# A change to a kernel

A Trainium2 kernel in raw Bass. Each change is traced through the code before it is run; then its result is given, and at the end why.

## The inputs

From the reference program:

~~~python
kernel_name = 'mk_seq_preln_d2_jaxref_r8_2521b6'
~~~

The reference program's inputs, by name, type and shape:

~~~text
L0_attn_x: float32 [2, 1024, 128]
L0_attn_w_qkv: float32 [384, 128]
L0_attn_w_proj: float32 [128, 128]
L0_attn_b_proj: float32 [128]
L0_attn_w_dwc: float32 [128, 3]
L0_attn_b_dwc: float32 [128]
L0_ffn_router_w: float32 [8, 128]
L0_ffn_w1: float32 [8, 128, 512]
L0_ffn_w2: float32 [8, 512, 128]
L1_attn_Wa: float32 [128, 128]
L1_attn_Wx: float32 [128, 128]
L1_attn_ba: float32 [128]
L1_attn_bx: float32 [128]
L1_attn_Lam: float32 [128]
L1_ffn_router_scale: float32 [128]
L1_ffn_router_w: float32 [128, 8]
L1_ffn_gating_w: float32 [8, 2, 256, 128]
L1_ffn_linear_w: float32 [8, 256, 128]
L1_ffn_per_expert_scale: float32 [8]
~~~

## The kernel

This version passes the check below. Parts that the changes do not touch are left out, as marked.

~~~python
import concourse.bass as bass
from concourse import mybir
from contextlib import ExitStack
BATCH, SEQ, CH = 2, 1024, 128
TOKENS = BATCH * SEQ
P = 128
TILES = TOKENS // P
TG = 4
GROUPS = TILES // TG
GT = TG * P
BT = TILES // BATCH
BG = GROUPS // BATCH
HEADS = 16
HD = CH // HEADS
FOCUS_EPS = 1e-6
LN_EPS = 1e-5
RMS_EPS = 1e-6
EXPERTS, TOP = 8, 2
HID0, HID1 = 512, 256
SLOT_TILES = TOKENS * TOP // P + EXPERTS - 1
PEEL, STEPS = 3, 6
ROUNDS = (SLOT_TILES - PEEL - 1) // STEPS
LAST = PEEL + ROUNDS * STEPS
EARLY = -((EXPERTS * (P - 1) - BT * P * TOP) // P)
assert PEEL + STEPS <= EARLY
SEGMENTS = 2 * EXPERTS
REG = TOKENS + P
DUMP = EXPERTS * REG
DUMP_TILES = SLOT_TILES - TOKENS * TOP // P + 1
XROWS = DUMP + DUMP_TILES * P
XW = CH + 2
NO_ROW = 1 << 20
CHUNK = 1024
WCOLS = EXPERTS * (HID0 + HID0 + 2 * HID1 + HID1)
CHUNKS = WCOLS // CHUNK
LOW_POOL = 5
CHUNKS0 = EXPERTS * 2 * HID0 // CHUNK
WRES = EXPERTS * 2 * HID0
UP_COLS = EXPERTS * 512
C_DWC, C_BDWC, C_BA, C_BX, C_LAM, C_RS, C_R0, C_R1, C_END = 0, 3, 4, 5, 6, 7, 8, 16, 24
def two_layers(nc, x, wqkv, wproj, cols, rows, wpack, wa, wx, out, upto=99):
    f32, f32r, i32, u32 = mybir.dt.float32, mybir.dt.float32r, mybir.dt.int32, mybir.dt.uint32
    ALU, ACT, AX = mybir.AluOpType, mybir.ActivationFunctionType, mybir.AxisListType
# ... lines 44 to 47 left out
    ys_d = [nc.dram_tensor(f"expert_out{l}", [TOP * TOKENS, CH], f32).ap() for l in range(2)]
    ctx = ExitStack()
    with ctx:
        def sb(name, shape, dt=f32):
            return ctx.enter_context(nc.sbuf_tensor(name, shape, dt))
        def sem(name):
            return ctx.enter_context(nc.semaphore(name))
        X = sb("X", [P, TILES, CH])
        XN = sb("XN", [P, TILES, CH])
        XNT = sb("XNT", [P, GROUPS, GT])
        BQ = sb("BQ", [P, 2, GROUPS, GT])
# ... lines 59 to 66 stand in the diff
        WP = sb("WP", [P, CH])
        WK = sb("WK", [P, 3, CH])
        WA = sb("WA", [P, CH])
        WX = sb("WX", [P, CH])
        COLS = sb("COLS", [P, C_END])
# ... lines 72 to 83 left out
        SBASE = sb("SBASE", [P, SEGMENTS + 1])
        ESTEP = sb("ESTEP", [P, SEGMENTS])
        SOFF = sb("SOFF", [P, 2, SEGMENTS + 1])
        SLEN = sb("SLEN", [P, 2, SEGMENTS])
        SEND = sb("SEND", [P, 2, SEGMENTS + 1])
        SROW = sb("SROW", [P, 2, SEGMENTS + 1])
        SDIF = sb("SDIF", [P, 2, SEGMENTS])
        JIDX = sb("JIDX", [P, SLOT_TILES])
# ... lines 92 to 96 left out
        EPSC = sb("EPSC", [P, 1])
        ST = sb("ST", [P, 4, TILES, 6])
        MV = sb("MV", [P, 4, TILES, 2])
        VE = sb("VE", [P, 5, TILES])
        RSTD = sb("RSTD", [P, 5, TILES])
        ALAM = sb("ALAM", [P, 1])
        RSC = sb("RSC", [P, EXPERTS])
        RMS = sb("RMS", [P, TILES])
        LG = sb("LG", [P, 2, TILES, EXPERTS])
        V8 = sb("V8", [P, 2, TILES, 8])
        I8 = sb("I8", [P, 2, TILES, 8], u32)
        IF = sb("IF", [P, 2, TILES, TOP])
        OH = sb("OH", [P, 2, TILES, TOP, EXPERTS])
        M = sb("M", [P, 2, BATCH, EXPERTS, BT])
        MC = sb("MC", [P, 2, BATCH, EXPERTS, BT])
        EX = sb("EX", [P, 2, TILES, 8])
        PR = sb("PR", [P, 2, TILES, 8])
        SP8 = sb("SP8", [P, 2, BT, EXPERTS])
        SPP = sb("SPP", [P, 2, BT, TOP, EXPERTS])
        SPS = sb("SPS", [P, 2, BT, TOP, EXPERTS])
        WARM = sb("WARM", [P, 2])
# ... lines 118 to 128 stand in the diff
        XH = [sb(f"XH{i}", [P, P], f32r) for i in range(3)]
        XL = [sb(f"XL{i}", [P, P], f32r) for i in range(3)]
        H = [xn[:, i * HID0:(i + 1) * HID0] for i in range(3)]
        G0 = [xnt[:, 512 + i * HID1:512 + (i + 1) * HID1] for i in range(3)]
        HH = [sb(f"HH{i}", [P, HID0], f32r) for i in range(3)]
        HL = [sb(f"HL{i}", [P, HID0], f32r) for i in range(3)]
        YS = [xnt[:, 1280 + i * CH:1280 + (i + 1) * CH] for i in range(3)]
        bank = [ctx.enter_context(nc.psum_tensor(f"bank{i}", [P, 512], f32)) for i in range(8)]
        Q, K = BQ[:, 0], BQ[:, 1]
        v_bank = [bank[3], bank[7]] * 2
# ... lines 139 to 146 stand in the diff
                at += low * UP_COLS
                return W[:, at:at + CHUNK]
            pairs = W[:, 2 * at:2 * (at + CHUNK)].rearrange("p (n two c) -> p n two c", two=2, c=CH)
            return pairs[:, :, low, :]
# ... lines 151 to 155 left out
        names = """x0 x1 x2 x3 wqkv wproj small wawx const dest wraw0 wraw1 whi wlo dumped out
          xnT_ps xnT q k v rq rk q2 k2 q3 k3 s3 r3 vr kv kvb
          num rden ot oT_ps o proj xb x1a bias_ps bias wk bd rsc alam
# ... lines 159 to 161 left out
        for n in """stats aggr ve rstd norm xs0 xs1 xs2 xt xh xl h1 gel h ht hh hl y ys yo0 yo1 yo2
              meta sent yrow ylo ysfree""".split():
            s[n] = sem("s_" + n)
        for l in range(2):
            for n in """nT_ps nT logit_ps lg exps ex sel rank_ps slot row copy scat0 scat1 rows padrow pads table
              mse rms sum
              yl0 yl1 yl2 yl3 res chain""".split():
# ... lines 169 to 177 left out
        def pipeline(engine, step):
# ... lines 179 to 183 left out
            for c in range(LAST, SLOT_TILES):
                step(c, None)
        def sp_ffn(sp, l):
            B, RB = l * SLOT_TILES, l * 16 * (SLOT_TILES // 3)
            sp.wait_ge(s[f"rows_{l}"], 1)
            sp.wait_ge(s[f"scat0_{l}"], 16 * BT * TOP)
# ... lines 190 to 201 left out
            sp.wait_ge(s[f"scat1_{l}"], 16 * BT * TOP)
# ... lines 203 to 208 left out
            for u in range(3):
                sp.wait_ge(s[f"yo{u}"], RB + 16 * (SLOT_TILES // 3))
# ... lines 211 to 217 left out
        def _(sp):
# ... lines 219 to 246 left out
            done = {1: "x1a", 2: "x1a", 3: "res_0", 4: "xc"}.get(upto, "res_1")
            for g in range(GROUPS):
                sp.wait_ge(s[done], g + 1)
                sp.dma_start(out_v[:, g * TG:(g + 1) * TG, :], X[:, g * TG:(g + 1) * TG, :]
                             ).then_inc(s["out"], 16)
            sp.wait_ge(s["out"], 16 * GROUPS)
        def pool_rstd(pool, l, g):
            sl = slice(g * TG, (g + 1) * TG)
            pool.wait_ge(s["ve"], l * GROUPS + g + 1)
# ... lines 256 to 285 left out
        def pool_sum(pool, l, g):
            pool.wait_ge(s[f"yl{g}_{l}"], 16 * TOP)
            nc.gpsimd.tensor_tensor(Q[:, g], Q[:, g], K[:, g], ALU.add).then_inc(s[f"sum_{l}"], 1)
        @block.gpsimd
        def _(pool):
            g_ = nc.gpsimd
# ... lines 292 to 303 left out
            const(g_.memset(PAD[:, :], 0.0))
            const(g_.affine_select(out=IDENT[:, :], in_=IDENT[:, :], compare_op=ALU.not_equal, fill=1.0,
                                   base=0, pattern=[[-1, P]], channel_multiplier=1), False)
            const(g_.affine_select(out=NLOWER[:, :], in_=NLOWER[:, :], compare_op=ALU.is_ge, fill=0.0,
                                   base=0, pattern=[[-1, P]], channel_multiplier=1), False)
            const(g_.memset(RESET[:, :, 0:1], 0.0), False)
            hm = HEADM[:, :].rearrange("p (h d) -> p h d", d=HD)
            const(g_.affine_select(out=hm, in_=hm, compare_op=ALU.is_ge, fill=0.0,
                                   base=0, pattern=[[-HD, HEADS], [0, HD]], channel_multiplier=1))
            const(g_.affine_select(out=hm, in_=hm, compare_op=ALU.is_ge, fill=0.0,
                                   base=HD - 1, pattern=[[HD, HEADS], [0, HD]], channel_multiplier=-1), False)
            const(g_.memset(PAD[:, CH:CH + 1], float(NO_ROW)), False)
            for b in range(BATCH):
                const(g_.memset(O[:, b, 0:1], 0.0), False)
                const(g_.memset(O[:, b, SEQ + 1:SEQ + 2], 0.0), False)
            const(g_.memset(EPSC[:, :], FOCUS_EPS), False)
            const(g_.iota(IOTA8[:, :], pattern=[[1, EXPERTS]], base=0, channel_multiplier=0,
                          allow_small_or_imprecise_dtypes=True), False)
            const(g_.iota(SBASE[:, 0:SEGMENTS].rearrange("p (a e) -> p a e", a=2),
                          pattern=[[0, 2], [REG, EXPERTS]], base=0, channel_multiplier=0,
                          allow_small_or_imprecise_dtypes=True), False)
            const(g_.memset(SBASE[:, SEGMENTS:], float(DUMP)), False)
            const(g_.memset(ESTEP[:, :], 1.0), False)
            const(g_.memset(SOFF[:, :, :], 0.0), False)
            const(g_.memset(SEND[:, :, 0:1], 0.0))
            const(g_.memset(ESTEP[:, EXPERTS - 1:EXPERTS], float(1 - EXPERTS)), False)
            const(g_.memset(ESTEP[:, SEGMENTS - 1:], 0.0), False)
            const(g_.iota(EBASE[:, :], pattern=[[REG, EXPERTS]], base=0, channel_multiplier=0,
                          allow_small_or_imprecise_dtypes=True), False)
            const(g_.iota(JIDX[:, :], pattern=[[1, SLOT_TILES]], base=0, channel_multiplier=0,
                          allow_small_or_imprecise_dtypes=True))
            assert c[0] == NC_TOTAL, c[0]
            for g in range(GROUPS):
                pool_rstd(pool, 0, g)
            wl = [0]
            def low(n, end=LOW_POOL):
                for _ in range(n):
                    k = wl[0]
                    if k >= end:
                        return
                    wl[0] += 1
                    pool.wait_ge(s["whi"], k + 1)
# ... lines 346 to 366 stand in the diff
                pool_rstd(pool, 1, 2)
                pool_rstd(pool, 1, 3)
                pool_scatter(pool, 0, 0, range(2, BT))
                pool_scatter(pool, 0, 1, range(BT))
            if upto >= 3:
                pool_ffn(pool, 0)
                if upto == 3:
                    for g in range(GROUPS):
                        pool_sum(pool, 0, g)
            if upto >= 4:
# ... lines 377 to 381 left out
                def gated_in(g):
                    pool.wait_ge(s["i"], g + 1)
                    g_.tensor_tensor(K[:, g], K[:, g], XNT[:, g], ALU.mult).then_inc(s["ix"], 1)
                gated_in(0)
                gated_in(1)
            if upto == 4:
                gated_in(2)
                gated_in(3)
            if upto >= 5:
# ... lines 391 to 403 left out
                for g in range(GROUPS):
                    pool_sum(pool, 1, g)
        def act_copy(act, dst, src, sm):
            nc.scalar.activation(dst, src, ACT.Copy).then_inc(s[sm], 1)
# ... lines 408 to 410 left out
        def act_second(act, l, b):
            sl = slice(b * BT, (b + 1) * BT)
            act.wait_ge(s["norm"], (2 * l + 1) * TILES + BT * (b + 1))
# ... lines 414 to 418 left out
        def act_ffn(act, l):
# ... lines 420 to 431 left out
            def high(c, i):
                act.wait_ge(s["ht"], tile(c, i) + (B + 1))
                act_copy(act, HH[c % 3][:, 0:F], bank[4 + c % 2][:, 0:F], "hh")
# ... lines 435 to 439 left out
            def step(c, i):
                if c + 1 < SLOT_TILES:
# ... lines 442 to 445 left out
                if c >= 1:
                    high(c - 1, i)
            first(0, None)
            pipeline(act, step)
            weigh_low(SLOT_TILES - 3, None)
            high(SLOT_TILES - 1, None)
            weigh_low(SLOT_TILES - 2, None)
            weigh_low(SLOT_TILES - 1, None)
        @block.scalar
        def _(act):
            a_ = nc.scalar
# ... lines 457 to 462 left out
            def high(n, end=CHUNKS0):
                for _ in range(n):
                    k = wh[0]
                    if k >= end:
                        return
                    wh[0] += 1
                    act.wait_ge(s[f"wraw{k % 2}"], 16 * (k // 2 + 1))
                    act_copy(act, part(k, 0), chunk(k), "whi")
            act.wait_ge(s["bias_ps"], 1)
            act_copy(act, BIAS[:, :], bank[7][:, 0:CH + EXPERTS], "bias")
            def turned(g):
                act.wait_ge(s["xnT_ps"], g + 1)
                act_copy(act, XNT[:, g], bank[g % 2][:, :], "xnT")
# ... lines 476 to 517 stand in the diff
                act_second(act, 0, 1)
                act_exps(act, 0, 1)
                a_.activation(WARM[:, 0:1], EPSC[:, :], ACT.Gelu)
            if upto >= 3:
                act_ffn(act, 0)
            if upto >= 4:
                act.wait_ge(s["y"], SLOT_TILES)
                high(2, CHUNKS)
                act.wait_ge(s["small"], 32)
                a_.activation(ALAM[:, :], COLS[:, C_LAM:C_LAM + 1], ACT.Sigmoid).then_inc(s["alam"], 1)
                def turned_in(g):
                    act.wait_ge(s["t3_ps"], g + 1)
                    act_copy(act, XNT[:, g], bank[g % 2][:, :], "t3")
                def gates(g):
                    act.wait_ge(s["res_0"], g + 1)
                    act.wait_ge(s["r_ps"], g + 1)
                    a_.activation(Q[:, g], bank[2 + g % 2][:, :], ACT.Sigmoid,
                                  bias=COLS[:, C_BA:C_BA + 1]).then_inc(s["r"], 1)
                    act.wait_ge(s["i_ps"], g + 1)
                    a_.activation(K[:, g], bank[4 + g % 2][:, :], ACT.Sigmoid,
                                  bias=COLS[:, C_BX:C_BX + 1]).then_inc(s["i"], 1)
                def decay(groups):
                    for g in groups:
                        act.wait_ge(s["r"], g + 1)
                        a_.activation(Q[:, g], Q[:, g], ACT.Exp, scale=-float(np.log(8.0))).then_inc(s["e"], 1)
                def scale_in(groups):
                    for g in groups:
                        act.wait_ge(s["t2"], g + 1)
                        a_.activation(XN[:, g * TG:(g + 1) * TG], XN[:, g * TG:(g + 1) * TG],
                                      ACT.Sqrt, scale=-1.0, bias=ONES[:, 0:1]).then_inc(s["sq"], 1)
# ... lines 548 to 575 left out
        def transposes(pe, dst, src, g, ln, sm_out):
            for t in range(TG):
                if ln is not None:
                    pe.wait_ge(s["norm"], ln * TILES + g * TG + t + 1)
                last = nc.tensor.transpose(dst[:, t * P:(t + 1) * P], src(t), IDENT[:, :])
            last.then_inc(s[sm_out], 1)
        def pe_turn(pe, l, g):
            if l == 1 and g >= 2:
                pe.wait_ge(s["nT_1"], g - 1)
            transposes(pe, turn_bank[l][g], lambda t: PB[:, 0, g * TG + t, 0:CH], g, 2 * l + 1, f"nT_ps_{l}")
        def pe_logits(pe, l, b):
            if l == 1:
                pe.wait_ge(s["rsc"], 1)
            rw = COLS[:, C_R0:C_R0 + EXPERTS] if l == 0 else RSC[:, :]
            for g in range(b * BG, (b + 1) * BG):
                pe.wait_ge(s[f"nT_{l}"], g + 1)
                for t in range(TG):
                    at = ((g % BG) * TG + t) * EXPERTS
                    last = nc.tensor.matmul(logit_bank[l][b][:, at:at + EXPERTS], XNT[:, g, t * P:(t + 1) * P],
                                            rw, start=True, stop=True)
            last.then_inc(s[f"logit_ps_{l}"], 1)
        def pe_rank(pe, l, b):
            pe.wait_ge(s[f"sel_{l}"], b + 1)
            o = rank_bank[l][b][:, 0:BT * EXPERTS].rearrange("p (t e) -> p t e", e=EXPERTS)
            nc.tensor.matmul(o, NLOWER[:, :], M[:, l, b].rearrange("p e t -> p t e"), start=True, stop=False)
            nc.tensor.matmul(o, ONES[:, :], MC[:, l, b].rearrange("p e t -> p t e"), start=False, stop=(b == 0))
            n = rank_bank[l][b][:, BT * EXPERTS:(BT + 1) * EXPERTS]
            before = MC[:, l, 0, :, BT - 1]
            if b == 1:
                nc.tensor.matmul(o, ONES[:, :], before.unsqueeze(1).to_broadcast([P, BT, EXPERTS]),
                                 start=False, stop=True)
            last = nc.tensor.matmul(n, ONES[:, :], before, start=True, stop=(b == 0))
            if b == 1:
                last = nc.tensor.matmul(n, ONES[:, :], MC[:, l, 1, :, BT - 1], start=False, stop=True)
            last.then_inc(s[f"rank_ps_{l}"], 1)
        def pe_ffn(pe, l):
# ... lines 612 to 657 left out
            def step(c, i):
                if c + 1 < SLOT_TILES:
                    xpose(c + 1, i)
                else:
                    pe.wait_ge(s["xl"], B + SLOT_TILES)
# ... lines 663 to 667 left out
                if c + 1 < SLOT_TILES:
# ... lines 669 to 673 left out
            hxpose(SLOT_TILES - 1, None)
            down(SLOT_TILES - 2, None)
            down(SLOT_TILES - 1, None)
        @block.tensor
        def _(pe):
# ... lines 679 to 687 left out
            def turn(g):
                if g >= 2:
                    pe.wait_ge(s["xnT"], g - 1)
                transposes(pe, bank[g % 2], lambda t: XN[:, g * TG + t, :], g, 0, "xnT_ps")
            def project(g):
                if g == 0:
                    pe.wait_ge(s["wqkv"], 16)
                    pe.wait_ge(s["bias"], 1)
# ... lines 696 to 701 stand in the diff
                last.then_inc(s["k"], 1)
                if g >= 1:
                    pe.wait_ge(s["rq"], g)
                mm(bank[4][:, :], WQKV[:, 0:CH], XNT[:, g], start=True, stop=True).then_inc(s["q"], 1)
                if g >= 2:
                    pe.wait_ge(s["vr"], g - 1)
                for t in range(TG):
                    last = mm(v_bank[g][:, t * P:(t + 1) * P], XNT[:, g, t * P:(t + 1) * P],
                              WQKV[:, 2 * CH:3 * CH], start=True, stop=True)
                last.then_inc(s["v"], 1)
            def kv_sum(g):
                pe.wait_ge(s["k3"], g + 1)
                pe.wait_ge(s["vr"], g + 1)
                if g == 2:
                    pe.wait_ge(s["kvb"], 2)
                for t in range(TG):
                    last = mm(bank[5][:, 0:CH + HEADS], K[:, g, t * P:(t + 1) * P], VR[:, g % 2, t, :],
                              start=(g % 2 == 0 and t == 0), stop=(g % 2 == 1 and t == TG - 1))
                last.then_inc(s["kv"], 1)
# ... lines 721 to 731 stand in the diff
                    last = mm(den_bank[g][:, t * HEADS:(t + 1) * HEADS], q_t, KSB[:, g // 2], start=True, stop=True)
# ... lines 733 to 742 stand in the diff
                pe.wait_ge(s["xnT"], GROUPS)
                if g >= 2:
                    pe.wait_ge(s["x1a"], g - 1)
                    if upto >= 2:
                        pe.wait_ge(s["nT_0"], g - 1)
                b, first = g // 2, (g % 2) * GT
                for t in range(TG):
                    for k in range(3):
                        at = first + t * P + k
                        last = mm(bank[g % 2][:, t * P:(t + 1) * P], O[:, b, at:at + P], WK[:, k, :],
                                  start=(k == 0), stop=(k == 2))
                last.then_inc(s["proj"], 1)
# ... lines 755 to 786 stand in the diff
                pe_turn(pe, 0, 3)
                pe_logits(pe, 0, 1)
                pe_rank(pe, 0, 1)
            if upto >= 3:
                pe_ffn(pe, 0)
            if upto >= 4:
                pe.wait_ge(s["wawx"], 32)
                def turned_in(g):
                    if g >= 2:
                        pe.wait_ge(s["t3"], g - 1)
                    transposes(pe, bank[g % 2], lambda t: XN[:, g * TG + t, :], g, 2, "t3_ps")
                def gate_products(g):
# ... lines 799 to 801 left out
                    mm(bank[2 + g % 2][:, :], WA[:, :], XNT[:, g], start=True, stop=True).then_inc(s["r_ps"], 1)
                    mm(bank[4 + g % 2][:, :], WX[:, :], XNT[:, g], start=True, stop=True).then_inc(s["i_ps"], 1)
                def scanned(g):
# ... lines 805 to 807 left out
                    b, first = g // 2, 1 + (g % 2) * GT
                    transposes(pe, bank[6 + g % 2], lambda t: O[:, b, first + t * P:first + (t + 1) * P], g,
# ... lines 810 to 816 left out
                pe.wait_ge(s["ys"], SLOT_TILES)
# ... lines 818 to 821 left out
                pe.wait_ge(s["r"], GROUPS)
                pe.wait_ge(s["i"], GROUPS)
                if upto >= 5:
                    pe_turn(pe, 1, 0)
                    pe_turn(pe, 1, 1)
                    pe_logits(pe, 1, 0)
# ... lines 828 to 836 left out
        def ln_stats(v, l, g, src):
            for t in range(g * TG, (g + 1) * TG):
                nc.vector.bn_stats(ST[:, l, t], src(t)).then_inc(s["stats"], 1)
            for t in range(g * TG, (g + 1) * TG):
                v.wait_ge(s["stats"], l * TILES + t + 1)
                nc.vector.bn_aggr(MV[:, l, t], ST[:, l, t]).then_inc(s["aggr"], 1)
            v.wait_ge(s["aggr"], l * TILES + TG * (g + 1))
            sl = slice(g * TG, (g + 1) * TG)
            nc.vector.tensor_scalar_add(VE[:, l, sl], MV[:, l, sl, 1], LN_EPS).then_inc(s["ve"], 1)
        def ln_norm(v, l, g, src, dst):
            v.wait_ge(s["rstd"], l * GROUPS + g + 1)
            for t in range(g * TG, (g + 1) * TG):
                nc.vector.tensor_scalar(dst(t), src(t), MV[:, l, t, 0:1], RSTD[:, l, t:t + 1],
                                        ALU.subtract, ALU.mult).then_inc(s["norm"], 1)
        def dve_mse(v, b):
            sl = slice(b * BT, (b + 1) * BT)
            v.wait_ge(s["rstd"], 3 * GROUPS + BG * (b + 1))
            ve = VE[:, 4, sl]
            nc.vector.tensor_tensor(ve, MV[:, 3, sl, 1], RSTD[:, 3, sl], ALU.mult).then_inc(s["msq"], 1)
            v.wait_ge(s["msq"], 2 * b + 1)
            nc.vector.tensor_tensor(ve, ve, RSTD[:, 3, sl], ALU.mult).then_inc(s["msq"], 1)
            v.wait_ge(s["msq"], 2 * b + 2)
            nc.vector.tensor_scalar_add(ve, ve, RMS_EPS).then_inc(s["mse_1"], 1)
        def dve_route(v, l, b, chain):
            V = nc.vector
            sl = slice(b * BT, (b + 1) * BT)
            def link(ins):
                chain[0] += 1
                ins.then_inc(s[f"chain_{l}"], 1)
                v.wait_ge(s[f"chain_{l}"], chain[0])
            def plain(ins):
                chain[0] += 1
                ins.then_inc(s[f"chain_{l}"], 1)
            logit = logit_bank[l][b][:, 0:BT * EXPERTS].rearrange("p (t e) -> p t e", e=EXPERTS)
            v.wait_ge(s[f"logit_ps_{l}"], b + 1)
            V.tensor_copy(LG[:, l, sl], logit).then_inc(s[f"lg_{l}"], 1)
            v.wait_ge(s[f"lg_{l}"], b + 1)
            for t in range(b * BT, (b + 1) * BT):
                plain(V.max(V8[:, l, t], LG[:, l, t]))
            v.wait_ge(s[f"chain_{l}"], chain[0])
            for t in range(b * BT, (b + 1) * BT):
                plain(V.max_index(I8[:, l, t], V8[:, l, t], LG[:, l, t]))
            v.wait_ge(s[f"chain_{l}"], chain[0])
            link(V.tensor_copy(IF[:, l, sl], I8[:, l, sl, 0:TOP]))
            full = [P, BT, TOP, EXPERTS]
            link(V.tensor_tensor(OH[:, l, sl], IOTA8[:, :].unsqueeze(1).unsqueeze(1).to_broadcast(full),
                                 IF[:, l, sl].unsqueeze(3).to_broadcast(full), ALU.is_equal))
            link(V.tensor_tensor(M[:, l, b].rearrange("p e t -> p t e"), OH[:, l, sl, 0], OH[:, l, sl, 1], ALU.add))
            flat = "p e t -> p (e t)"
            V.tensor_tensor_scan(MC[:, l, b].rearrange(flat), RESET[:, :, :].rearrange(flat),
                                 M[:, l, b].rearrange(flat), 0.0, ALU.mult, ALU.add
                                 ).then_inc(s[f"sel_{l}"], 1)
            less = V.tensor_tensor(EX[:, l, sl], V8[:, l, sl], V8[:, l, sl, 0:1].to_broadcast([P, BT, 8]),
                                   ALU.subtract)
            if l == 0:
                less.then_inc(s["exps_0"], 1)
            else:
                plain(less)
                v.wait_ge(s["rms_1"], b + 1)
                link(V.tensor_scalar_mul(RMS[:, sl], RSTD[:, 4, sl], float(np.float32(CH) ** np.float32(-0.5))))
                V.tensor_tensor(EX[:, l, sl], EX[:, l, sl], RMS[:, sl].unsqueeze(2).to_broadcast([P, BT, 8]),
                                ALU.mult).then_inc(s["exps_1"], 1)
        def dve_slots(v, l, b, chain):
            V = nc.vector
            sl = slice(b * BT, (b + 1) * BT)
            def link(ins):
                chain[0] += 1
                ins.then_inc(s[f"chain_{l}"], 1)
                v.wait_ge(s[f"chain_{l}"], chain[0])
            v.wait_ge(s[f"rank_ps_{l}"], b + 1)
            rank = rank_bank[l][b][:, 0:BT * EXPERTS].rearrange("p (t e) -> p t e", e=EXPERTS)
            sp8, spp = SP8[:, b], SPP[:, b]
            full = [P, BT, TOP, EXPERTS]
            link(V.tensor_tensor(sp8, rank, EBASE[:, :].unsqueeze(1).to_broadcast([P, BT, EXPERTS]), ALU.add))
            link(V.tensor_tensor(spp, sp8.unsqueeze(2).to_broadcast(full), OH[:, l, sl], ALU.mult))
            with nc.allow_low_precision(reason="whole numbers below 2**24: exact"):
                V.tensor_reduce(SL[:, l, sl], spp, AX.X, ALU.add).then_inc(s[f"slot_{l}"], 1)
        def dve_weights(v, l, b, chain):
            V = nc.vector
            sl = slice(b * BT, (b + 1) * BT)
            def link(ins):
                chain[0] += 1
                ins.then_inc(s[f"chain_{l}"], 1)
                v.wait_ge(s[f"chain_{l}"], chain[0])
            full = [P, BT, TOP, EXPERTS]
            v.wait_ge(s[f"ex_{l}"], b + 1)
            pr = PR[:, l, sl]
            two = [P, BT, TOP]
            link(V.tensor_reduce(pr[:, :, 0:1], EX[:, l, sl], AX.X, ALU.add))
            link(V.reciprocal(pr[:, :, 1:2], pr[:, :, 0:1]))
            prob = pr[:, :, 2:4]
            link(V.tensor_tensor(prob, EX[:, l, sl, 0:TOP], pr[:, :, 1:2].to_broadcast(two), ALU.mult))
            link(V.tensor_tensor(pr[:, :, 4:5], prob[:, :, 0:1], prob[:, :, 1:2], ALU.add))
            if l == 1:
                link(V.tensor_scalar(pr[:, :, 6:7], pr[:, :, 4:5], 0.0, None, ALU.is_gt))
                link(V.tensor_tensor(pr[:, :, 4:5], pr[:, :, 4:5], pr[:, :, 6:7], ALU.mult))
                link(V.tensor_scalar(pr[:, :, 6:7], pr[:, :, 6:7], -1.0, 1.0, ALU.mult, ALU.add))
                link(V.tensor_tensor(pr[:, :, 4:5], pr[:, :, 4:5], pr[:, :, 6:7], ALU.add))
            link(V.reciprocal(pr[:, :, 5:6], pr[:, :, 4:5]))
            wt = PB[:, :, sl, CH + 1:CH + 2].rearrange("p k t a -> p t (k a)")
            if l == 0:
                V.tensor_tensor(wt, prob, pr[:, :, 5:6].to_broadcast(two), ALU.mult).then_inc(s["row_0"], 1)
            else:
                link(V.tensor_tensor(prob, prob, pr[:, :, 5:6].to_broadcast(two), ALU.mult))
                spp = SPS[:, b]
                link(V.tensor_tensor(spp, OH[:, l, sl],
                                     BIAS[:, CH:].unsqueeze(1).unsqueeze(1).to_broadcast(full), ALU.mult))
                link(V.tensor_reduce(pr[:, :, 6:8], spp, AX.X, ALU.add))
                V.tensor_tensor(wt, prob, pr[:, :, 6:8], ALU.mult).then_inc(s["row_1"], 1)
        def dve_early(v, l, chain):
            V = nc.vector
            def link(ins):
                chain[0] += 1
                ins.then_inc(s[f"chain_{l}"], 1)
                v.wait_ge(s[f"chain_{l}"], chain[0])
# ... lines 952 to 956 left out
        def dve_table(v, l, chain, weights_between):
            V = nc.vector
            def link(ins):
                chain[0] += 1
                ins.then_inc(s[f"chain_{l}"], 1)
                v.wait_ge(s[f"chain_{l}"], chain[0])
            v.wait_ge(s[f"rank_ps_{l}"], BATCH)
            n = rank_bank[l][1][:, BT * EXPERTS:(BT + 1) * EXPERTS]
            V.tensor_tensor(CNTI[:, l, 0], n, EBASE[:, :], ALU.add).then_inc(s[f"padrow_{l}"], 1)
# ... lines 966 to 987 left out
        def dve_ffn(v, l):
# ... lines 989 to 997 left out
            def weigh(c, i):
                v.wait_ge(s["ylo"], tile(c, i) + (B + 1))
                V.scalar_tensor_tensor(YS[c % 3][:, :], bank[6 + c % 2][:, 0:CH], META[:, l, column(c, i), 1],
                                       YS[c % 3][:, :], ALU.mult, ALU.add).then_inc(s["ys"], 1)
                V.tensor_copy(YROW[c % 3][:, :], META[:, l, column(c, i), 0]).then_inc(s["yrow"], 1)
            def gate(c, i):
                v.wait_ge(s["gel"], tile(c, i) + (B + 1))
                V.tensor_tensor(H[c % 3][:, 0:F], bank[1 + c % 3][:, F:2 * F], G0[c % 3][:, :], ALU.mult
# ... lines 1006 to 1010 left out
            def step(c, i):
                if c + 1 < SLOT_TILES:
# ... lines 1013 to 1021 left out
            weigh(SLOT_TILES - 3, None)
            hlow(SLOT_TILES - 1, None)
            weigh(SLOT_TILES - 2, None)
            weigh(SLOT_TILES - 1, None)
        def dve_residual(v, l, g):
            v.wait_ge(s[f"sum_{l}"], g + 1)
            sl = slice(g * TG, (g + 1) * TG)
            nc.vector.tensor_tensor(X[:, sl], X[:, sl], Q[:, g].rearrange("p (t c) -> p t c", t=TG), ALU.add
                                    ).then_inc(s[f"res_{l}"], 1)
        @block.vector
        def _(v):
            V = nc.vector
            xrow = lambda t: X[:, t, :]
            v.wait_ge(s["small"], 32)
            v.wait_ge(s["const"], NC_TOTAL)
# ... lines 1037 to 1049 stand in the diff
                v.wait_ge(s["s3"], g + 1)
                if g >= 2:
                    v.wait_ge(s["kv"], g - 1)
                V.reciprocal(VR[:, g % 2, :, CH:], S3[:, g % 2]).then_inc(s["r3"], 1)
                v.wait_ge(s["r3"], g + 1)
                v.wait_ge(s["v"], g + 1)
                full = [P, TG, HEADS, HD]
                V.tensor_tensor(VR[:, g % 2, :, 0:CH].rearrange("p t (h d) -> p t h d", d=HD),
                                v_bank[g][:, :].rearrange("p (t h d) -> p t h d", t=TG, d=HD),
                                VR[:, g % 2, :, CH:].unsqueeze(3).to_broadcast(full), ALU.mult).then_inc(s["vr"], 1)
            def kv_block(b):
                v.wait_ge(s["kv"], 2 * b + 2)
                V.tensor_tensor(KV[:, b], bank[5][:, 0:CH], HEADM[:, :], ALU.mult).then_inc(s["kvb"], 1)
                V.scalar_tensor_tensor(KSB[:, b], bank[5][:, CH:CH + HEADS], FOCUS_EPS, HEADM[:, 0:P:HD],
                                       ALU.add, ALU.mult).then_inc(s["kvb"], 1)
            def attended(g):
                v.wait_ge(s["num"], g + 1)
                V.reciprocal(RD[:, g % 2], den_bank[g][:, 0:TG * HEADS].rearrange(
                    "p (t h) -> p t h", t=TG)).then_inc(s["rden"], 1)
                v.wait_ge(s["rden"], g + 1)
                if g >= 2:
                    v.wait_ge(s["oT_ps"], g - 1)
                V.tensor_tensor(OTM[:, g % 2].rearrange("p t (h d) -> p t h d", d=HD),
                                num_bank[g][:, :].rearrange("p (t h d) -> p t h d", t=TG, d=HD),
                                RD[:, g % 2].unsqueeze(3).to_broadcast([P, TG, HEADS, HD]), ALU.mult
                                ).then_inc(s["ot"], 1)
            def projected(g):
                v.wait_ge(s["proj"], g + 1)
                v.wait_ge(s["xb"], g + 1)
                V.tensor_tensor(X[:, g * TG:(g + 1) * TG, :],
                                bank[g % 2][:, :].rearrange("p (t c) -> p t c", t=TG),
                                X[:, g * TG:(g + 1) * TG, :], ALU.add).then_inc(s["x1a"], 1)
            def stats(g):
                v.wait_ge(s[f"x{g}"], 16)
                ln_stats(v, 0, g, xrow)
            def norm(g):
                ln_norm(v, 0, g, xrow, lambda t: XN[:, t, :])
# ... lines 1087 to 1110 stand in the diff
            def stats_in(l, g, done, n):
                v.wait_ge(s[done], n)
                ln_stats(v, l, g, xrow)
            def low(first, end):
                for k in range(first, end):
                    v.wait_ge(s["whi"], k + 1)
                    v.wait_ge(s["wlo"], k)
# ... lines 1118 to 1123 stand in the diff
                projected(3)
            if upto >= 2:
# ... lines 1126 to 1138 stand in the diff
                stats_in(1, 2, "x1a", 3)
                stats_in(1, 3, "x1a", 4)
                ln_norm(v, 1, 2, xrow, pbrow)
                ln_norm(v, 1, 3, xrow, pbrow)
                low(LOW_POOL, LOW_POOL + 2)
                dve_route(v, 0, 1, chain)
                dve_weights(v, 0, 1, chain)
                dve_slots(v, 0, 1, chain)
                dve_table(v, 0, chain, lambda: low(LOW_POOL + 2, CHUNKS0))
            if upto >= 3:
                dve_ffn(v, 0)
                if upto == 3:
                    for g in range(GROUPS):
                        dve_residual(v, 0, g)
            if upto >= 4:
                v.wait_ge(s["y"], SLOT_TILES)
                low(CHUNKS0, CHUNKS0 + 2)
                def norm3(g):
                    ln_norm(v, 2, g, xrow, lambda t: XN[:, t, :])
# ... lines 1158 to 1163 left out
                def carried(g):
                    v.wait_ge(s["alam"], 1)
                    v.wait_ge(s["e"], g + 1)
                    V.tensor_scalar_mul(Q[:, g], Q[:, g], ALAM[:, :]).then_inc(s["at"], 1)
                    v.wait_ge(s["at"], g + 1)
                    at = Q[:, g].rearrange("p (t c) -> p t c", t=TG)
                    V.tensor_tensor(XN[:, g * TG:(g + 1) * TG], at, at, ALU.mult).then_inc(s["t2"], 1)
                def recurrence(g):
                    v.wait_ge(s["sq"], g + 1)
                    v.wait_ge(s["ix"], g + 1)
                    V.tensor_tensor(K[:, g], K[:, g], XN[:, g * TG:(g + 1) * TG].rearrange("p t c -> p (t c)"),
                                    ALU.mult).then_inc(s["bt"], 1)
# ... lines 1176 to 1180 left out
                    V.tensor_tensor_scan(O[:, b, first:first + GT], Q[:, g], K[:, g],
                                         0.0 if g % 2 == 0 else O[:, b, first - 1:first],
                                         ALU.mult, ALU.add).then_inc(s["yscan"], 1)
                def added(g):
                    v.wait_ge(s["yT"], g + 1)
                    V.tensor_tensor(X[:, g * TG:(g + 1) * TG, :],
                                    bank[6 + g % 2][:, :].rearrange("p (t c) -> p t c", t=TG),
                                    X[:, g * TG:(g + 1) * TG, :], ALU.add).then_inc(s["xc"], 1)
# ... lines 1189 to 1200 left out
            if upto >= 5:
                chain = [0]
# ... lines 1203 to 1263 left out
~~~

## The check

Each version is built for the chip and then run in the instruction-level simulator with its race detector on. The run must end, and the outputs must be finite and agree with the reference within bounds. A version can fail by a data race, a semaphore race, a deadlock, NaN or inf, wrong values, a read of memory that it has not written, or a refusal by the build. The simulator fills memory that was never written with NaN and refuses most reads of bytes that still belong to an earlier tile. The race detector takes semaphore waits and drains, with what follows from them, as order. Queue order serves between TensorE's matmuls and transposes, except in the row-tile case below; on another engine it does not order a compute instruction's write after an earlier compute instruction's read, whatever the distance. It also counts as data races, when nothing orders them, two engines on one PSUM bank and 32-partition quadrant, reads included; two matmuls from different row tiles of one tiling mode into one bank and quadrant; and two Pool instructions in which different Q7 cores both read or both write the same 16 partitions, the cores being counted from each operand's start partition. A wait on an engine's compute instruction covers its earlier compute instructions. Most reads of SBUF or PSUM bytes last written under another tensor's name are refused, padding included.

## Change 1, to the kernel above

~~~diff
--- before.py
+++ after.py
@@ -59,8 +59,6 @@
         O = sb("O", [P, BATCH, SEQ + 2])
         PBF = sb("PBF", [P, TOP * TILES * XW])
         PB = PBF[:, :].rearrange("p (k t c) -> p k t c", k=TOP, t=TILES)
-        SQ = PBF[:, 0:4 * GT].rearrange("p (a b n) -> p a b n", a=2, b=2)
-        OTM = PBF[:, 4 * GT:6 * GT].rearrange("p (b t c) -> p b t c", b=2, t=TG)
         W = sb("W", [P, 2 * WRES], f32r)
         RAW = sb("RAW", [P, 2, CHUNK])
         WQKV = sb("WQKV", [P, 3 * CH])
@@ -118,11 +116,15 @@
         SL = sb("SL", [P, 2, TILES, TOP], i32)
         CNT = sb("CNT", [P, 2, 4, EXPERTS])
         CNTI = sb("CNTI", [P, 2, 3, EXPERTS], i32)
-        TE = sb("TE", [P, 2, SLOT_TILES * SEGMENTS])
+        TEF = sb("TEF", [P, 2 * SLOT_TILES * SEGMENTS])
+        TE = TEF[:, :].rearrange("p (a n) -> p a n", a=2)
+        OTM = TEF[:, 0:2 * GT].rearrange("p (b t c) -> p b t c", b=2, t=TG)
         TR = sb("TR", [P, 3, SLOT_TILES])
         TBL = sb("TBL", [P, 2, 2, SLOT_TILES], i32)
         xnt = XNT[:, :, :].rearrange("p g n -> p (g n)")
         xn = XN[:, :, :].rearrange("p t c -> p (t c)")
+        SQK = [XN[:, 0:TG], XNT[:, 0], XN[:, 0:TG], XN[:, 2 * TG:3 * TG]]
+        SQQ = [XN[:, TG:2 * TG], XNT[:, 1], XN[:, TG:2 * TG], XN[:, 3 * TG:]]
         XS = [xnt[:, i * XW:(i + 1) * XW] for i in range(3)]
         META = sb("META", [P, 2, SLOT_TILES, 2])
         YROW = [sb(f"YROW{i}", [P, 1], i32) for i in range(3)]
@@ -139,8 +141,8 @@
         num_bank = [bank[6], bank[4]] * 2
         den_bank = [bank[2], bank[1], bank[2], bank[5]]
         turn_bank = [[bank[0], bank[1], bank[3], bank[7]], [bank[0], bank[1]] * 2]
-        logit_bank = [[bank[6], bank[2]], [bank[2], bank[3]]]
-        rank_bank = [[bank[4], bank[5]], [bank[4], bank[5]]]
+        logit_bank = [[bank[3], bank[2]], [bank[2], bank[3]]]
+        rank_bank = [[bank[7], bank[5]], [bank[4], bank[5]]]
         def part(c, low):
             at = (c if c < CHUNKS0 else c - CHUNKS0) * CHUNK
             if at < UP_COLS:
@@ -346,21 +348,21 @@
                     g_.tensor_tensor(part(k, 1), chunk(k), part(k, 0).bitcast(f32), ALU.subtract
                                      ).then_inc(s["wlo"], 1)
             pool.wait_ge(s["bias"], 1)
+            g_.iota(PB[:, :, :, CH:CH + 1].rearrange("p k t a -> p k (t a)"),
+                    pattern=[[TOKENS, TOP], [P, TILES]], base=0, channel_multiplier=1,
+                    allow_small_or_imprecise_dtypes=True).then_inc(s["dest"], 1)
             for g in range(GROUPS):
                 pool.wait_ge(s["norm"], TG * (g + 1))
                 g_.tensor_tensor(X[:, g * TG:(g + 1) * TG, :], X[:, g * TG:(g + 1) * TG, :],
                                  BIAS[:, 0:CH].unsqueeze(1).to_broadcast([P, TG, CH]), ALU.add
                                  ).then_inc(s["xb"], 1)
-                low(1)
+                if g >= 1:
+                    low(1)
             if upto < 2:
                 low(CHUNKS0)
             if upto >= 2:
                 pool_rstd(pool, 1, 0)
                 pool_rstd(pool, 1, 1)
-                pool.wait_ge(s["o"], GROUPS)
-                g_.iota(PB[:, :, :, CH:CH + 1].rearrange("p k t a -> p k (t a)"),
-                        pattern=[[TOKENS, TOP], [P, TILES]], base=0, channel_multiplier=1,
-                        allow_small_or_imprecise_dtypes=True).then_inc(s["dest"], 1)
                 low(1)
                 pool.wait_ge(s["dest"], 1)
                 pool_scatter(pool, 0, 0, range(0, 2))
@@ -476,42 +478,47 @@
             def squares(g):
                 act.wait_ge(s["k"], g + 1)
                 a_.activation(K[:, g], bank[2][:, :], ACT.Relu).then_inc(s["rk"], 1)
-                act.wait_ge(s["rk"], g + 1)
-                if g >= 2:
-                    act.wait_ge(s["k3"], g - 1)
-                a_.activation(SQ[:, 1, g % 2], K[:, g], ACT.Square, bias=EPSC[:, :]).then_inc(s["k2"], 1)
                 act.wait_ge(s["q"], g + 1)
                 a_.activation(Q[:, g], bank[4][:, :], ACT.Relu).then_inc(s["rq"], 1)
-                act.wait_ge(s["rq"], g + 1)
-                if g >= 2:
-                    act.wait_ge(s["q3"], g - 1)
-                a_.activation(SQ[:, 0, g % 2], Q[:, g], ACT.Square, bias=EPSC[:, :]).then_inc(s["q2"], 1)
+                if g == 1:
+                    act.wait_ge(s["v"], 2)
+                if g == 2:
+                    act.wait_ge(s["q3"], 1)
+                for src, dst, ready, done in ((K, SQK, "rk", "k2"), (Q, SQQ, "rq", "q2")):
+                    act.wait_ge(s[ready], g + 1)
+                    x = src[:, g] if g == 1 else src[:, g].rearrange("p (t c) -> p t c", t=TG)
+                    a_.activation(dst[g], x, ACT.Square, bias=EPSC[:, :]).then_inc(s[done], 1)
             def attention_out(g):
                 act.wait_ge(s["oT_ps"], g + 1)
-                act_copy(act, O[:, g // 2, 1 + (g % 2) * GT:1 + (g % 2 + 1) * GT], v_bank[g][:, :],
+                act_copy(act, O[:, g // 2, 1 + (g % 2) * GT:1 + (g % 2 + 1) * GT], num_bank[g][:, :],
                          "o")
             turned(0)
-            for g in range(GROUPS):
-                if g + 1 < GROUPS:
-                    turned(g + 1)
-                squares(g)
-                if g < 2:
-                    high(1)
+            turned(1)
+            squares(0)
+            squares(1)
+            turned(2)
             high(1)
+            squares(2)
+            high(1)
+            turned(3)
             attention_out(0)
             attention_out(1)
             high(1)
-            attention_out(2)
-            high(1)
-            attention_out(3)
+            squares(3)
+            if upto < 2:
+                attention_out(2)
+                attention_out(3)
             if upto < 2:
                 high(CHUNKS0)
             if upto >= 2:
                 act_turned(act, 0, 0)
                 act_turned(act, 0, 1)
                 act_second(act, 0, 0)
+                high(1)
                 act_exps(act, 0, 0)
-                high(2)
+                attention_out(2)
+                attention_out(3)
+                high(3)
                 act_turned(act, 0, 2)
                 act_turned(act, 0, 3)
                 high(CHUNKS0)
@@ -696,6 +703,9 @@
                 pe.wait_ge(s["xnT"], g + 1)
                 if g >= 1:
                     pe.wait_ge(s["rk"], g)
+                if g == 3:
+                    pe.wait_ge(s["rden"], 1)
+                    pe.wait_ge(s["o"], 2)
                 for t in range(TG):
                     last = mm(bank[2][:, t * P:(t + 1) * P], XNT[:, g, t * P:(t + 1) * P],
                               WQKV[:, CH:2 * CH], start=True, stop=True)
@@ -721,11 +731,10 @@
             def attend(g):
                 pe.wait_ge(s["kvb"], 2 * (g // 2 + 1))
                 pe.wait_ge(s["q3"], g + 1)
-                pe.wait_ge(s["rk"], GROUPS)
-                pe.wait_ge(s["rq"], GROUPS)
-                pe.wait_ge(s["xnT"], GROUPS)
+                pe.wait_ge(s["rk"], 3 if g < 2 else 4)
+                pe.wait_ge(s["rq"], 3 if g < 2 else 4)
                 if g >= 2:
-                    pe.wait_ge(s["ot"], g - 1)
+                    pe.wait_ge(s["o"], g - 1)
                 for t in range(TG):
                     q_t = Q[:, g, t * P:(t + 1) * P]
                     mm(num_bank[g][:, t * P:(t + 1) * P], q_t, KV[:, g // 2], start=True, stop=True)
@@ -733,10 +742,7 @@
                 last.then_inc(s["num"], 1)
             def turn_out(g):
                 pe.wait_ge(s["ot"], g + 1)
-                pe.wait_ge(s["vr"], GROUPS - 1 + g % 2)
-                if g >= 2:
-                    pe.wait_ge(s["o"], g - 1)
-                transposes(pe, v_bank[g], lambda t: OTM[:, g % 2, t, :], g, None, "oT_ps")
+                transposes(pe, num_bank[g], lambda t: OTM[:, g % 2, t, :], g, None, "oT_ps")
             def output(g):
                 pe.wait_ge(s["o"], 2 * (g // 2) + 2)
                 pe.wait_ge(s["wk"], 3)
@@ -755,32 +761,33 @@
             turn(0)
             turn(1)
             project(0)
-            turn(2)
             project(1)
             kv_sum(0)
-            turn(3)
+            turn(2)
+            kv_sum(1)
             project(2)
-            kv_sum(1)
-            project(3)
             attend(0)
             attend(1)
-            kv_sum(2)
             turn_out(0)
             turn_out(1)
-            kv_sum(3)
+            pe.wait_ge(s["rden"], 2)
+            turn(3)
             output(0)
             output(1)
+            project(3)
+            kv_sum(2)
+            if upto >= 2:
+                pe_turn(pe, 0, 0)
+                pe_turn(pe, 0, 1)
+                pe_logits(pe, 0, 0)
+            kv_sum(3)
+            if upto >= 2:
+                pe_rank(pe, 0, 0)
             attend(2)
             attend(3)
             turn_out(2)
             turn_out(3)
-            if upto >= 2:
-                pe_turn(pe, 0, 0)
-                pe_turn(pe, 0, 1)
-                pe_logits(pe, 0, 0)
             output(2)
-            if upto >= 2:
-                pe_rank(pe, 0, 0)
             output(3)
             if upto >= 2:
                 pe_turn(pe, 0, 2)
@@ -1037,13 +1044,13 @@
             V.tensor_scalar_mul(BD[:, :], ONES[:, :], COLS[:, C_BDWC:C_BDWC + 1]).then_inc(s["bd"], 1)
             V.tensor_scalar_mul(RSC[:, :], COLS[:, C_R1:C_R1 + EXPERTS], COLS[:, C_RS:C_RS + 1]
                                 ).then_inc(s["rsc"], 1)
-            def cube(src, g, i, ready, done):
+            def cube(src, g, squares, ready, done):
                 v.wait_ge(s[ready], g + 1)
-                V.scalar_tensor_tensor(src[:, g], src[:, g], FOCUS_EPS, SQ[:, i, g % 2], ALU.add, ALU.mult
-                                       ).then_inc(s[done], 1)
+                x = src[:, g] if g == 1 else src[:, g].rearrange("p (t c) -> p t c", t=TG)
+                V.scalar_tensor_tensor(x, x, FOCUS_EPS, squares[g], ALU.add, ALU.mult).then_inc(s[done], 1)
             def features(g):
-                cube(K, g, 1, "k2", "k3")
-                cube(Q, g, 0, "q2", "q3")
+                cube(K, g, SQK, "k2", "k3")
+                cube(Q, g, SQQ, "q2", "q3")
                 v.wait_ge(s["k3"], g + 1)
                 V.tensor_reduce(S3[:, g % 2], K[:, g].rearrange("p (t h d) -> p t h d", t=TG, d=HD), AX.X, ALU.add
                                 ).then_inc(s["s3"], 1)
@@ -1087,24 +1094,22 @@
             stats(0)
             stats(1)
             norm(0)
+            norm(1)
             stats(2)
-            norm(1)
+            norm(2)
+            features(0)
+            features(1)
+            kv_block(0)
+            stats(3)
+            norm(3)
             v.wait_ge(s["wproj"], 16)
             V.tensor_scalar_mul(WK[:, 0], WP[:, :], COLS[:, 0:1]).then_inc(s["wk"], 1)
             V.tensor_scalar_mul(WK[:, 2], WP[:, :], COLS[:, 2:3]).then_inc(s["wk"], 1)
             V.scalar_tensor_tensor(WK[:, 1], WP[:, :], COLS[:, 1:2], WP[:, :], ALU.mult, ALU.add
                                    ).then_inc(s["wk"], 1)
-            norm(2)
-            features(0)
-            stats(3)
-            norm(3)
-            features(1)
-            features(2)
-            kv_block(0)
             attended(0)
             attended(1)
-            features(3)
-            kv_block(1)
+            features(2)
             projected(0)
             projected(1)
             pbrow = lambda t: PB[:, 0, t, 0:CH]
@@ -1118,6 +1123,8 @@
                     V.tensor_tensor(part(k, 1), chunk(k), part(k, 0).bitcast(f32), ALU.subtract
                                     ).then_inc(s["wlo"], 1)
             if upto < 2:
+                features(3)
+                kv_block(1)
                 attended(2)
                 attended(3)
                 projected(2)
@@ -1126,13 +1133,15 @@
                 chain = [0]
                 stats_in(1, 0, "x1a", 1)
                 stats_in(1, 1, "x1a", 2)
+                ln_norm(v, 1, 0, xrow, pbrow)
+                ln_norm(v, 1, 1, xrow, pbrow)
+                features(3)
+                dve_route(v, 0, 0, chain)
+                kv_block(1)
+                dve_weights(v, 0, 0, chain)
+                dve_slots(v, 0, 0, chain)
                 attended(2)
                 attended(3)
-                ln_norm(v, 1, 0, xrow, pbrow)
-                ln_norm(v, 1, 1, xrow, pbrow)
-                dve_route(v, 0, 0, chain)
-                dve_weights(v, 0, 0, chain)
-                dve_slots(v, 0, 0, chain)
                 projected(2)
                 projected(3)
                 dve_early(v, 0, chain)
~~~

### Trace

1. Hunks in order.
 - SQ and OTM leave PBF. OTM becomes a view of TEF columns 0:1024, and TE a view of the same TEF. SQK/SQQ become views of XN and XNT.
 - logit_bank[0][0] goes from bank 6 to 3, and rank_bank[0][0] from 4 to 7.
 - Pool: the destination iota moves before the bias adds and drops its wait on `o`; one `low` is skipped at g=0.
 - Act: `squares` is rewritten, attention_out reads num_bank, and the order changes.
 - PE: project(3) gains waits on rden and o. attend's rk and rq waits are relaxed for g < 2, its xnT wait goes and its `ot` wait becomes one on `o`; turn_out targets num_bank and loses the `vr` and `o` waits, and the order changes.
 - DVE: cube reads SQK/SQQ, and the order changes.

2. Shapes. SLOT_TILES = 2048*2/128+7 = 39, so TEF has 2*39*16 = 1248 columns and OTM needs 2*512 = 1024. It fits. One tensor name covers both, so the name rule is not touched. TE is written by DVE in dve_table (lines left out) after attended(3) in DVE order. OTM's last readers are PE's turn_out(2), turn_out(3). DVE waits `proj` ≥ 4 in projected(3) before dve_early, and output(3) follows turn_out(3) on PE, so TE writes come after the reads.

3. SQK[0] = XN[:,0:4] overwrites norm group 0. Its reader is turn(0). Act writes squares(0) after turned(0), which waits `xnT_ps` ≥ 1. SQQ[0] = XN[:,4:8] is group 1, read by turn(1), and turned(1) precedes. Closed. SQK[1] = XNT[:,0] and SQQ[1] = XNT[:,1] are read by project(0), project(1) for k, q and v. Act waits `v` ≥ 2 at g=1; v is the last of project(1), so all reads are done.

4. SQK[2]/SQQ[2] reuse XN[:,0:8]. Readers were cube(K,0) and cube(Q,0) on DVE; Act waits `q3` ≥ 1, and k3 is earlier on DVE. SQK[3] = XN[:,8:12] (group 2) and SQQ[3] = XN[:,12:16] (group 3): turn(2), turn(3) are covered by turned(2), turned(3) before squares(3). The norm writers precede those transposes.

5. Later uses of XNT[:,0], XNT[:,1]: act_turned(0,0) and act_turned(0,1) write them with nT. Act waits nT_ps. The readers of SQK[1] are cubes on DVE (features(1)). pe_turn(0,0) waits `norm` ≥ 16+t+1, and the layer-1 ln_norm comes after features(1) on DVE, so the chain orders it. XNT[:,2:] for act_turned(0,2) comes after project(2), project(3) on PE before pe_turn(0,2). Good.

6. K and Q reads by DVE cube. For g≠1, `src[:, g].rearrange(...)` against XN slices gives [P,4,128]; for g=1 it is [P,512] against XNT. The shapes match.

7. PB iota: PB column CH is written by Pool early. PBF no longer holds SQ or OTM, so nothing later overwrites column 128; pbrow writes 0:CH and the weights write CH+1. `dest` is still waited. The iota has a wait on `bias` only and touches otherwise idle bytes.

8. PSUM on PE, in order. turn(0)→bank 0, turn(1)→bank 1. project(0): k bank 2, q bank 4, v bank 3. project(1): k bank 2 after rk ≥ 1, q bank 4 after rq ≥ 1, v bank 7. kv_sum(0)→bank 5. turn(2)→bank 0 after xnT ≥ 1. kv_sum(1). project(2): bank 2 after rk ≥ 2, bank 4 after rq ≥ 2, and bank 3 after vr ≥ 1.

9. attend(0): num bank 6, den bank 2. attend(1): num bank 4, den bank 1. Is bank 2 free of Act's relu(2)? `rk` ≥ 3 and `rq` ≥ 3 for g<2 cover banks 2 and 4. Bank 1 last held turn(1), read by turned(1); Act's turned(1) precedes rk 3, so it is closed. Bank 6 is fresh.

10. turn_out(0)→bank 6 waits `ot` ≥ 1, and attended(0)'s final DVE read of bank 6 increments ot. turn_out(1)→bank 4 likewise. Act's attention_out reads bank 6/4 after oT_ps.
 turn(3)→bank 1: den_bank[1] is bank 1, read by the reciprocal in attended(1). PE waits `rden` ≥ 2 and xnT ≥ 2. Closed.

11. output(0)→bank 0: `xnT` ≥ 4 covers turned(2) reading bank 0 and turned(3) reading bank 1. It waits o ≥ 2, supplied by attention_out(0), attention_out(1), which follow turned(3) on Act; turn(3) is before output on PE. No cycle there. output(1)→bank 1 likewise.

12. project(3): bank 2 needs rk ≥ 3 and the den_bank[0] reads done, given by `rden` ≥ 1. Bank 4 holds the oT of g=1; `o` ≥ 2 covers it, as well as rq ≥ 3. v_bank[3] = bank 7 waits vr ≥ 2. kv_sum(2)→bank 5 waits kvb ≥ 2, k3 ≥ 3, vr ≥ 3; features(2) precedes projected(0) on DVE.
 Does features(2) wait on something late? Its `v` ≥ 3 and k2/q2 ≥ 3 come from project(2) and squares(2). Both precede.

13. Layer-1 turn: turn_bank[0] = [0,1,3,7]. pe_turn(0,0)→bank 0 after output(0); DVE's projected(0) reads bank 0 and ln_norm is after it. Bank 1 is the same. pe_logits(0,0)→bank 3: its last reader was DVE's features(2) (v_bank[2]), and `norm` from ln_norm(1,·) is later on DVE. project(3)'s v is in bank 7. Closed. logits read nT ≥ 1, 2 from Act: act_turned sits after squares(3) there.

14. kv_sum(3) waits k3 ≥ 4 and vr ≥ 4 from features(3), which on DVE follows ln_norm(1,0/1). Before that, DVE needs only x1a and rstd. Pool's pool_rstd(1,0) comes after the xb loop with low(1) at g=1..3. The low calls need `whi` ≥ 1, 2, 3. Act supplies whi with high(1) after turned(2), after squares(2) and after attention_out(1): three in total before squares(3). low at g=3 waits whi ≥ 3, supplied before squares(3). The high calls also reuse raw chunks via wraw (reload waits left out); chunk 2 needs chunk 0's low, done by Pool at g=1, after norm ≥ 8. Closed.
 `low(1)` after pool_rstd(1,1) needs whi ≥ 4: Act's high(1) after act_second(0,0). It needs chunk 3, whose reload depends on wlo of chunk 1, done at g=2.

15. Can act_second(0,0) be reached? It needs norm ≥ 24, from ln_norm(1,0/1). Then act_exps(0,0) waits exps_0 from dve_route(0,0), which needs logit_ps_0. On PE those logits precede kv_sum(3), so there is no wait on it.
 high(3) comes after attention_out(3) on Act, for k=4..6. Pool's lows end at LOW_POOL=5, and DVE takes 5, 6 by low(5,7) after ln_norm(1,3). High k=6 needs chunk 4's low to be done, by Pool (whose call for it is left out or in scatter code); k=4 needs wlo 3. Pool's low(1) for k=3 was met with whi ≥ 4. Is low k=4 issued by Pool early enough? Before, lows were k=0..3 in the loop and k=4 at `low(1)` after the iota. Now k=0..2 are in the loop and k=3 at that place, so k=4 would have to come from lines 346–366.

16. Those lines, as the diff prints them: `low(1)`, `pool.wait_ge(s["dest"], 1)`, `pool_scatter(pool, 0, 0, range(0, 2))`, then to `pool_rstd(pool, 1, 2)`. The context ends after the scatter and the next printed line is `pool_rstd(pool, 1, 2)`. The hunk's new range is 348–368, and the file's "lines 346 to 366 stand in the diff" abuts `pool_rstd(pool, 1, 2)`. So all Pool code is visible up to pool_scatter(0,1), and no further low appears. Old count: 4 + 1 = 5 = LOW_POOL. New count: 3 + 1 = 4. The low of chunk 4 is issued by nobody under upto ≥ 2 unless hidden code does it.

17. Consequence. DVE runs `low(LOW_POOL, LOW_POOL + 2)` with k=5, and waits `whi` ≥ 6 and `wlo` ≥ 5. wlo reaches 4 from Pool. Is any low hidden before that? After pool_scatter comes pool_ffn, whose body falls in lines 256–285; it is defined before the `low` closure, at another scope, so it cannot call it. Line 16's count should be checked against the hunk: old lines 346–366 are 21 lines, and the hunk prints up to `pool_scatter(pool, 0, 0, range(0, 2))`. Counting the old side: two lines of low, the bias wait, the loop of six lines (for, wait, three tensor lines, low), `if upto < 2` two, `if upto >= 2` one, two rstd, the wait, three iota, low, dest, scatter: 2+1+6+2+1+2+1+3+1+1+1 = 21. All are printed.

18. Thus DVE blocks at `v.wait_ge(s["wlo"], 5)`: chunk 4 is never subtracted. Act's high k=6 also wants its RAW half reloaded after chunk 4's low. dve_route(0,1) never runs, so Act's act_exps(0,1) and Pool's scatter of the second half cannot run. CHUNKS0 = 8 chunks for 8192 columns, so chunk 4 is a real one.

19. Remaining places. attend(2): num bank 6 after o ≥ 1, den bank 2 after rk ≥ 4. attend(3): bank 4, and den bank 5 after kvb ≥ 4. pe_rank(0,0) uses bank 7, whose last reader is features(3); `sel_0` follows it on DVE. No race is seen there.

20. The buffer moves trace as ordered, while the low-half count drops from five to four against LOW_POOL = 5. The stall is certain on every schedule and no earlier fault was found, so the forecast is a hang at DVE's `wlo` wait.

Verdict before the run: it deadlocks (chance of passing: 6 in 100).

### Result

The version deadlocked.

~~~text
DeadlockException: Deadlock detected!
simulate(): machine quiescent with 53 timeline(s) still parked — deadlock:
  core 0 I-1235: parked on SemWait { wait: SyncWait { sync_type: semaphore, id: 197, ant_name: Some("s_slot_0"), wait_mode: sem_ge_imm, wait_value: Some(2), wait_reg: None }, receive_overhead_ns: 8 }
  core 0 I-1786: parked on SemWait { wait: SyncWait { sync_type: semaphore, id: 110, ant_name: Some("s_wraw0"), wait_mode: sem_ge_imm, wait_value: Some(64), wait_reg: None }, receive_overhead_ns: 8 }
[cut]
~~~

## Trying a fix

Steps 16 to 18 found it. `s_wraw0` at 64 is Act's wait for k=6; `s_slot_0` at 2 awaits DVE's second `dve_slots`; other parked waits are cut. Pool needs a fifth `low(1)` after the first scatter: restoring it at g=0 would deadlock g=3 against `pool_rstd(1,0)`.

~~~diff
--- before.py
+++ after.py
@@ -367,4 +367,5 @@
                 pool.wait_ge(s["dest"], 1)
                 pool_scatter(pool, 0, 0, range(0, 2))
+                low(1)
                 pool_rstd(pool, 1, 2)
                 pool_rstd(pool, 1, 3)
~~~

Pool then performs k=0 to 4, so `wlo` reaches 5 and DVE can take k=5. The new wait for `whi` at 5 is met in `high(3)`, after attention_out(3); nothing printed on that path waits for the later `pool_rstd(1, 2)`. The reload for k=6 should then proceed. The left-out reload code and a race hidden behind the stall, among the moved PSUM banks, remain the risks. Chance of passing: 85 in 100.

The patched version passed the check.

The run confirms that the fifth low call ends the deadlock and that the sequence passes the check; the patched version was not run on a chip. It cures the fault and keeps the whole change. `pool_rstd(pool, 1, 2)` now waits behind `whi` at 5, which Act supplies after `attention_out(3)`. `low(2)` in place of the call before the first scatter would also restore the count. The deadlock named for g=0 was not run.

## Why change 1 failed

The deciding rule is that a wait for a count needs that many increments on some path that does not wait for the waiter. It comes from the code. Before the change four loop calls and one after the iota made up `LOW_POOL`. A chip would hang too: the Trainium skill's page on debugging hangs names unsatisfiable semaphore waits.

The trace in hindsight. The forecast was right. Steps 16 and 17 decided it by counting Pool's low calls, and the 21 lines of the old hunk leave none hidden there. Step 18 also foresaw the stall of Act at chunk 6, which the message fits.

Steps 14, 15 and 18 rested on left-out reload lines for the link from a chunk's low half to the next load of its RAW half. Step 17 is right that `pool_ffn` cannot call `low`, which is local to the Pool block and is not passed to it. The bodies of `pool_rstd`, `pool_scatter` and `pool_ffn` are left out, so that none of them increments `wlo` in another way is inferred. The message as printed does not show DVE's park at `wlo`. The patched version passed with the buffer and bank moves in place, so the check found no second fault in them.

To carry over. When a change drops or moves a call that advances a shared chunk counter, recount the calls on each engine against the constant where the next engine takes over, and against the buffer reloads that depend on the count. Then check that the waits in front of each call can be met without that call or anything behind it on the engine that makes it.
